# Graph network: first layer, three relational and attention layers, gated fusion

A Trainium2 kernel in raw Bass, and a series of changes to it. Each change is traced through the code, then its result is given.

The kernel runs a first aggregation over 100000 edges and then three layers, each with a relational and an attention branch that are fused, and in the first of the three also gated. GPSIMD gathers source rows into `rows`, VectorE builds one-hot windows and attention scores, ScalarE takes the exponentials and copies PSUM out, and TensorE sums edges into the banks of `RING`. Between layers, TensorE forms node rows in 7 chunks, ScalarE copies them into `rows`, and VectorE splits each row into three bf16 pieces for the next table. Each layer also spreads per-node terms into `er_b` through banks 6 and 7 and zeroes banks 0, 1 and 3 before its sweep. Counting semaphores order the engines, and linkers order dependent steps within VectorE.

## The inputs

The reference program's inputs, by name, type and shape:

~~~text
x: float32 [3125, 128]
src: int32 [100000]
dst: int32 [100000]
edge_type_16: int32 [100000]
edge_weight: float32 [100000]
L0_gnn_W: float32 [128, 128]
L0_gnn_b: float32 [128]
L0_gnn_gamma: float32 [128]
L0_gnn_beta: float32 [128]
L1_gnn_W_rel: float32 [3, 16, 128, 128]
L1_gnn_b_rel: float32 [3, 128]
L1_gnn_W_loop: float32 [3, 128, 128]
L1_gnn_W_gat: float32 [3, 128, 128]
L1_gnn_attn_l: float32 [3, 4, 32]
L1_gnn_attn_r: float32 [3, 4, 32]
L1_gnn_b_gat: float32 [3, 128]
L1_gnn_W_fuse: float32 [256, 128]
L1_gnn_b_fuse: float32 [128]
L1_gnn_W_gate: float32 [129, 128]
L1_gnn_b_gate: float32 [128]
~~~

## The kernel

This version passes the check below. Parts that the changes do not touch are left out, as marked.

~~~python
import numpy as np
import concourse.bass as bass
from concourse import mybir
from contextlib import ExitStack
F32 = mybir.dt.float32
I32 = mybir.dt.int32
BF16 = mybir.dt.bfloat16
F16 = mybir.dt.float16
ALU = mybir.AluOpType
ACT = mybir.ActivationFunctionType
AX = mybir.AxisListType.X
D = 128
N = 3125
E = 100000
R = 16
H = 4
DH = D // H
L = 3
P = 125
TILES = E // P
KT = 4
PASSES = TILES // KT
NP = 5
TS = NP * KT
RING = (0, 1, 2, 0, 1)
SUPERS = PASSES // NP
W = 20
RC = R * W
HC = H * W
CH = 500
CHUNKS = -(-N // CH)
NPAD = CHUNKS * CH
CT = CH // P
CH2 = CT * D
PARTS = 3
SPLIT = D + H
ROW = SPLIT + PARTS * D // 2
SLOTS = TS // CT
LOOPED = (CHUNKS - 1) // 2 * 2
ER_EARLY = 3
LOOPED_ROWS = SLOTS // 2 * 2
SR = 100
SC = E // SR
SK = SC // P
HK = SK // 2
NR = -(-N // W)
FAR = 1.0e30
NONE = -1.0e28
WIDE = 60.0
WEIGHT_LOADS = 13 + 2 * L
EMPTY = 1.0e-37
OUT_PARTS = ((0, 8), (8, 16), (16, N // P))
EPS = 1e-5
SLOPE = 0.2
def spread(ap, dim, n):
    ap = ap.unsqueeze(dim)
    shape = list(ap.shape)
    shape[dim] = n
    return ap.broadcast_to(shape)
def chunks(engine, looped):
    with engine.Fori(0, looped // 2) as two:
        for b in range(2):
            yield engine.snap(two * 2 + b), CT, b
    for c in range(looped, CHUNKS):
        yield c, min(CT, N // P - c * CT), c % 2
def build(nc, x, src, dst, etype, eweight, w0, b0, gamma, beta, wrel, brel, wloop, wgat,
          attnl, attnr, bgat, wfuse, bfuse, wgate, bgate, out, tables, x1_dram, most_dram):
    ctx = ExitStack()
    with ctx:
        def sb(name, shape, dt=F32):
            return ctx.enter_context(nc.sbuf_tensor(name, shape, dt))
        def psum(name, shape):
            return ctx.enter_context(nc.psum_tensor(name, shape, F32))
        def sem(name):
            return ctx.enter_context(nc.semaphore(name))
# ... lines 76 to 89 left out
        GAMMA, BETA, BFUSE, BGATE, WTW, GB, TW = range(7)
        BREL, BGAT = 8, 8 + L
# ... lines 92 to 152 left out
        def S(name):
            if name not in s:
                s[name] = sem(name)
            return s[name]
# ... lines 157 to 159 left out
        WRITES = (-(-CHUNKS // 2), CHUNKS // 2)
# ... lines 161 to 237 left out
        def _(pool):
# ... lines 239 to 252 left out
            def restart(done):
                pool.nop(nofuse=True)
                pool.dma_reset(gather_sems)
                pool.sem_clear(gather_sems)
                pool.sem_inc(S(done), 1)
            for stage_no in range(L + 1):
# ... lines 259 to 286 left out
                with pool.Fori(0, rounds) as j:
                    with pool.Fori(0, SUPERS // 2) as two:
                        for b in range(2):
# ... lines 290 to 292 left out
                            for i in range(NP):
# ... lines 294 to 298 left out
                                for t in range(i * KT, (i + 1) * KT):
# ... lines 300 to 302 left out
                                    ).then_inc(gathered[i], 16)
                    pool.wait_ge(S("passes_done"), ((rounds * stage_no + j) * SUPERS + (SUPERS + 1)) * NP)
                    if stage_no:
                        pool.wait_ge(S("scores_set"), ((rounds * l + j) * SUPERS + SUPERS) * NP)
                    restart("restarted")
                def stage_features(c, tiles, b, n, source, ready, count):
                    pool.wait_ge(S(ready), count)
                    pool.wait_ge(S("rows_major"), n + 1)
                    pool.nop(nofuse=True)
                    nc.gpsimd.tensor_copy(staged[b][:, 0:tiles * P], source[:, bass.ds(c * CH, tiles * P)]
                                          ).then_inc(S("staged"), 1)
# ... lines 314 to 322 left out
                if stage_no < L:
                    nc.gpsimd.memset(acc[:, 0:2, :], 0.0)
                    nc.gpsimd.memset(acc[:, 2, :], EMPTY).then_inc(S("sums_cleared"), 1)
                    pool.wait_ge(S("rows_major"), k0 + CHUNKS + 2)
                    nc.gpsimd.memset(agg_flat[:, :], 0.0).then_inc(S("zeros_set"), 1)
        @block.tensor
        def _(pe):
            def mm(o, a, b, start=True, stop=True):
                return nc.tensor.matmul(o, a, b, start=start, stop=stop)
            pe.wait_ge(S("ident_set"), 1)
# ... lines 333 to 353 left out
            mm(bank[6][:, 0:L], wfuse_sb[:, 0, :], cols[:, BREL:BREL + L], True, False)
            mm(bank[6][:, 0:L], wfuse_sb[:, 1, :], cols[:, BGAT:BGAT + L], False, True).then_inc(S("biases_fused"), 1)
            pe.wait_ge(S("w0_scaled"), 1)
            mm(bank[3][:, D:2 * D], centre[:, 0, :], w0t[:, :]).then_inc(S("w0_folded"), 1)
            mm(bank[7][0:P, 0:D], stage[3][:, D:D + P], stage[4][:, 0:D]).then_inc(S("beta_row"), 1)
            pe.wait_ge(S("loops_kept"), 1)
            for l in range(L):
                m = mm(bank[0][:, l * D:(l + 1) * D], stage[2][:, l * D:(l + 1) * D], wfuse_sb[:, 0, :])
            m.then_inc(S("loops_fused"), 1)
            pe.wait_ge(S("weight_rows"), 1)
            mm(bank[4][:, 0:1], ones[0:SR, :], small[0:SR, 8:9]).then_inc(S("weight_total"), 1)
            pe.wait_ge(S("rounds_set"), 1)
            wide = pe.alloc_register("wide")
            rounds = pe.value_load(rounds_i[0:1, 0:1], min_val=1, max_val=NR)
            def rows_product(n, tiles, b, width, w):
                pe.wait_ge(S("staged"), n + 1)
                pe.wait_ge(S("pair_kept"), n + 1)
                for k in range(tiles):
                    t = mm(pair[b][:, k, 0:width], staged[b][:, k * P:(k + 1) * P], w)
                t.then_inc(S("rows_major"), 1)
            def spread_er(c, tiles, l):
                width = tiles * P + (W if tiles < CT else 0)
                for h in range(H):
                    pe.wait_ge(S("er_kept"), (c + l * CHUNKS) * H + (h + 1))
                    mm(bank[6 + h % 2][0:P, 0:width], wr_b[:, h, :], h_t[:, bass.ds(c * CH, width)]
                       ).then_inc(S("er_major"), 1)
            def project(stage_no, qa):
                pe.wait_ge(S("agg_kept"), qa * NP + 2 * stage_no)
                pe.wait_ge(S("part_ready"), qa + stage_no)
                for r in range(R):
                    mm(bank[4][:, 0:NP * W], wrel_sb[:, r, :], agg[:, :, r * W:(r + 1) * W],
                       r == 0, r == R - 1)
                for h in range(H):
                    m = mm(bank[5][h * DH:(h + 1) * DH, 0:NP * W],
                           wgat_sb[:, stage_no - 1, h * DH:(h + 1) * DH],
                           agg[:, :, RC + h * W:RC + (h + 1) * W])
                m.then_inc(S("projected"), 1)
            for stage_no in range(L + 1):
                if stage_no:
                    pe.wait_ge(wrel_loaded, 16 * stage_no)
                    l = stage_no - 1
                    pe.wait_ge(S("pair_kept"), (stage_no + 1) * CHUNKS + 2)
                    pe.nop(nofuse=True)
                    with pe.Fori(0, ER_EARLY) as c:
                        spread_er(c, CT, l)
                    pe.wait_ge(S("el_max"), stage_no)
                    nc.tensor.transpose(bank[5][0:2 * H, 0:P], small[0:P, 0:2 * H], ident[0:P, 0:P]
                                        ).then_inc(S("el_max_t"), 1)
                    pe.wait_ge(S("el_diag"), stage_no)
                    mm(bank[2][0:P, 0:2 * H], ones[0:2 * H, 0:P], small[0:2 * H, 20:20 + 2 * H]
                       ).then_inc(S("el_max_b"), 1)
                    l = stage_no - 1
                    with pe.Fori(ER_EARLY, CHUNKS - 1) as c:
                        spread_er(c, CT, l)
                    spread_er(CHUNKS - 1, N // P - (CHUNKS - 1) * CT, l)
                    pe.wait_ge(S("el_wide_set"), stage_no)
                    pe.nop(nofuse=True)
                    pe.load(wide, el_wide[0:1, :])
                    with pe.If_eq(wide, 1):
                        pe.wait_ge(S("er_kept"), CHUNKS * H * stage_no + 2)
                        with pe.Fori(0, rounds) as j:
                            with pe.Fori(0, PASSES) as g:
                                pe.wait_ge(S(f"most_cols{l}"), j * PASSES + (g + 2))
                                nc.tensor.transpose(bank[7][0:HC, 0:P], mwin_f[:, 0, :], ident[0:P, 0:P]
                                                    ).then_inc(S(f"most_turned{l}"), 1)
                                pe.wait_ge(S(f"most_spread{l}"), j * PASSES + (g + 1))
                                mm(bank[2][0:H, 0:W], head_of, most_rhs).then_inc(S(f"most_heads{l}"), 1)
                        pe.wait_ge(S(f"most_kept{l}"), rounds * PASSES)
                        pe.wait_ge(S(f"most_restarted{l}"), rounds + 1)
                        pe.nop(nofuse=True)
                    pe.wait_ge(S("zeros_set"), stage_no)
                    for k in (RING[3], RING[4], 3):
                        m = mm(bank[k][:, 0:RC + HC], ones[:, :], agg_flat[:, 0:RC + HC])
                    m.then_inc(S("banks_zeroed"), 1)
                with pe.Fori(0, rounds) as j:
                    pe.wait_ge(S("restarted"), j + (1 if stage_no == 0 else rounds * stage_no + 1))
                    pe.nop(nofuse=True)
                    with pe.Fori(0, SUPERS) as sp_no:
                        q = pe.snap((rounds * stage_no + j) * SUPERS + sp_no)
                        if stage_no == 0:
                            pe.wait_ge(S("hits_set"), q + 1)
                            pe.wait_ge(S("sum_kept"), q + 1)
                            for i in range(NP):
                                pe.wait_ge(gathered[i], (sp_no + 1) * (16 * KT))
# ... lines 438 to 441 left out
                        else:
                            qa = pe.snap((rounds * (stage_no - 1) + j) * SUPERS + sp_no)
                            for i in range(NP):
# ... lines 445 to 447 left out
                                for t in range(KT):
                                    for k in range(PARTS):
                                        c0 = 2 * SPLIT + k * D
                                        mm(bank[RING[i]][:, 0:RC], rows_b[:, i * KT + t, c0:c0 + D],
                                           rel[:, RING[i], t, :], t == 0 and k == 0, t == KT - 1 and k == PARTS - 1)
                                pe.wait_ge(S("weights_set"), qa * NP + (i + 2))
                                for t in range(KT):
                                    mm(bank[RING[i]][:, RC:RC + HC], rows[:, i * KT + t, 0:D],
# ... lines 456 to 466 left out
                if stage_no == 0:
                    for c, tiles, b in chunks(pe, LOOPED):
                        rows_product(c, tiles, b, 2 * D, centre[:, :, :].rearrange("p a d -> p (a d)"))
                    for c in range(CHUNKS):
                        last = min((c + 1) * CT, N // P)
                        pe.wait_ge(S("x1_rows"), 1 + [last <= b for _, b in OUT_PARTS].index(True))
                        if c >= 2:
                            pe.wait_ge(S("h_set"), c - 1)
# ... lines 475 to 478 left out
                else:
# ... lines 480 to 482 left out
                    for c, tiles, b in chunks(pe, LOOPED):
# ... lines 484 to 489 left out
                        pe.wait_ge(S("branches"), n + 1)
                        mm(bank[1][:, 0:width], wfuse_sb[:, 1, :], acc[:, 1, cc], False, True).then_inc(S("fused"), 1)
                    if l == 0:
                        for c, tiles, b in chunks(pe, LOOPED):
# ... lines 494 to 505 left out
        def _(dve):
            v = nc.vector
            def linker(name, base=0):
                n = [0]
                def link(ins):
                    n[0] += 1
                    ins.then_inc(S(name), 1)
                    dve.wait_ge(S(name), base + n[0])
                return link
# ... lines 515 to 534 left out
            for a in range(3):
                for half in range(2):
# ... lines 537 to 539 left out
                    ins = v.tensor_scalar(o, i_, scale[a], None, ALU.mult)
                    ins.then_inc(S("edges_tiled"), 1)
            dve.wait_ge(S("edges_tiled"), 6)
            for k, c in enumerate((0, 1, 4, 5)):
# ... lines 544 to 581 left out
                          ).then_inc(S("folded"), 1)
            dve.wait_ge(S("attn_loaded"), 32)
            for i, o in enumerate((wl, wr)):
                link(v.tensor_tensor(attn_b[i], attn_b[i], wgat_sb[:, :, :].rearrange("p l d -> p (l d)"), ALU.mult))
                ins = v.tensor_reduce(o[:, :, :].rearrange("p l h -> p (l h)"),
                                      attn_b[i].rearrange("p (g j) -> p g j", j=DH), AX, ALU.add)
                link(ins)
            wide = dve.alloc_register("wide")
            rounds = dve.value_load(rounds_i[0:1, 0:1], min_val=1, max_val=NR)
            for n, name in enumerate(("part_kept", "sum_kept", "part_ready", "weights_set", "pair_kept", "er_kept",
                                      "gate_set")):
                v.memset(small[0:1, 120 + n:121 + n], 0.0).then_inc(S(name), 2 if name in ("er_kept", "pair_kept") else 1)
            def add_part(n3, addr, name, base, done):
                lk = linker(name, base)
                for i in range(NP):
                    a = acc[:, 0:n3, bass.ds(addr[i], W)]
                    ins = v.tensor_tensor(a, a, part[:, 0:n3, i * W:(i + 1) * W], ALU.add)
                    if i < NP - 1:
                        lk(ins)
                ins.then_inc(S(done), 1)
            cur = [dve.alloc_register(f"base{i}") for i in range(NP)]
            prev = [dve.alloc_register(f"prev{i}") for i in range(NP)]
            def values(regs):
                return [dve.snap(r_, min_val=0, max_val=N) for r_ in regs]
            def start_round(name, j, keyed):
                nk = 7 if keyed else 3
                lk = linker(name, j * (nk + 1))
                if keyed:
                    dve.wait_ge(S("weights_set"), j * PASSES + 1)
                lk(v.tensor_scalar(base_f, gbase[:, :], float(N), None, ALU.min))
                lk(v.tensor_copy(base_i[:, :, 0:NP], base_f.rearrange("p (s a) -> p s a", a=NP)))
                lk(v.tensor_tensor(ld[:, :].rearrange("p (a b) -> p a b", b=KT),
                                   dst_t[:, :].rearrange("p (a b) -> p a b", b=KT),
                                   spread(gbase[:, :], 2, KT), ALU.subtract))
                if keyed:
                    lk(v.tensor_scalar(relkey[:, :], ld[:, :], -(W - 1) / 2.0, None, ALU.add))
                    lk(v.tensor_tensor(relkey[:, :], relkey[:, :], relkey[:, :], ALU.mult))
                    lk(v.tensor_scalar(relkey[:, :], relkey[:, :], (W / 2.0) ** 2, 1.0e5, ALU.is_gt, ALU.mult))
                    lk(v.tensor_tensor(relkey[:, :], relkey[:, :], ld[:, :], ALU.add))
                    v.tensor_tensor(relkey[:, :], relkey[:, :], ety_t[:, :], ALU.add)
                dve.nop(nofuse=True)
            def end_round(name, j, keyed):
                nk = 7 if keyed else 3
                v.tensor_scalar(gbase[:, :], gbase[:, :], float(W), None, ALU.add).then_inc(S(name), 1)
                dve.wait_ge(S(name), j * (nk + 1) + (nk + 1))
                dve.nop(nofuse=True)
            def find_most(l):
# ... lines 629 to 665 left out
                dve.wait_ge(S(f"most_restarted{l}"), rounds + 1)
                v.memset(small[0:1, 131:132], 0.0).then_inc(S(f"window_used{l}"), 1)
                lk = linker(f"most_end{l}")
                lk(v.memset(most_el, 0.0))
            def sweep(stage_no, exact):
# ... lines 671 to 673 left out
                with dve.Fori(0, rounds) as j:
                    jl = dve.snap(rounds * l + j) if stage_no else j
                    start_round("rounds_layer" if stage_no else "rounds_first", jl, stage_no > 0)
                    if exact:
                        v.memset(small[0:1, 130:131], 0.0).then_inc(S(f"bases_set{l}"), 1)
                    if stage_no:
                        dve.wait_ge(S("er_kept"), CHUNKS * H * stage_no + 2)
                    dve.wait_ge(S("restarted"), j + (1 if stage_no == 0 else rounds * stage_no + 1))
                    dve.nop(nofuse=True)
                    with dve.Fori(0, SUPERS) as sp_no:
# ... lines 684 to 695 left out
                        else:
# ... lines 697 to 700 left out
                            for i in range(NP):
                                g0 = i * KT
                                lk = linker("score_steps", (qa * NP + i) * 3)
                                er_w = er_b[0:P, :, bass.ds(bases[i], W)]
                                dve.wait_ge(gathered[i], (sp_no + 1) * (16 * KT))
                                v.tensor_tensor(raw, spread(far[:, g0:g0 + KT, :], 2, H),
                                                spread(rows[:, g0:g0 + KT, D:D + H], 3, W), ALU.add)
                                most = mwin[:, 0, :, :] if exact else spread(gmx[:, :], 2, W)
                                if exact:
                                    dve.wait_ge(S(f"window_loaded{l}"), ((ql * NP) + (i + 1)) * 16)
                                lk(v.tensor_tensor(mwin[:, 0, :, :], er_w, most, ALU.add))
                                v.tensor_tensor(raw, raw, spread(er_w, 1, KT), ALU.add)
                                lk(v.scalar_tensor_tensor(out=mwin[:, 1, :, :], in0=mwin[:, 0, :, :], scalar=SLOPE,
                                                          in1=mwin[:, 0, :, :], op0=ALU.mult, op1=ALU.max))
                                if exact:
                                    v.memset(small[0:1, 131:132], 0.0).then_inc(S(f"window_used{l}"), 1)
                                dve.wait_ge(S("weights_set"), qa * NP + (i + 1))
                                lk(v.scalar_tensor_tensor(out=score_f, in0=raw_f, scalar=SLOPE, in1=raw_f,
                                                          op0=ALU.mult, op1=ALU.max))
                                v.tensor_tensor(score_f, score_f,
                                                spread(mwin[:, 1, :, :].rearrange("p h w -> p (h w)"), 1, KT),
                                                ALU.subtract).then_inc(S("scores_set"), 1)
                                dve.wait_ge(S("passes_done"), q * NP + (4, 5, 5, 6, 7)[i])
                                for t in range(KT):
                                    ins = v.tensor_scalar(rel[:, RING[i], t, :], iota16[:, :],
                                                          relkey[:, bass.ds(sp_no * TS + (g0 + t), 1)], None,
                                                          ALU.is_equal)
                                ins.then_inc(S("onehots"), 1)
                                if i == 2:
                                    addr = values(prev)
                                    dve.wait_ge(S("part_ready"), qa + (stage_no + 1))
                                    add_part(3, addr, "added", qa * (NP - 1), "part_kept")
                            for a, b in zip(prev, bases):
                                dve.reg_mov(a, b)
                    end_round("rounds_layer" if stage_no else "rounds_first", jl, stage_no > 0)
            for stage_no in range(L + 1):
                l = stage_no - 1
                if stage_no:
                    lk = linker("largest_el", (stage_no - 1) * 5)
                    dve.wait_ge(S("el_kept"), CHUNKS * stage_no)
                    els = el_all[:, 0:N // P, :].rearrange("p n h -> p h n")
                    v.tensor_reduce(small[0:P, 0:H], els, AX, ALU.max)
                    lk(v.tensor_reduce(small[0:P, 8:8 + H], els, AX, ALU.min))
                    v.tensor_scalar(small[0:P, H:2 * H], small[0:P, 8:8 + H], -1.0, None, ALU.mult
                                    ).then_inc(S("el_max"), 1)
                    dve.wait_ge(S("el_max_t"), stage_no)
                    lk(v.tensor_reduce(small[0:2 * H, 16:17], bank[5][0:2 * H, 0:P], AX, ALU.max))
                    v.tensor_scalar(small[0:2 * H, 20:20 + 2 * H], ident[0:2 * H, 0:2 * H], small[0:2 * H, 16:17],
                                    None, ALU.mult).then_inc(S("el_diag"), 1)
                    dve.wait_ge(S("el_max_b"), stage_no)
                    lk(v.tensor_copy(gmx[:, :], bank[2][0:P, 0:H]))
                    lk(v.tensor_tensor(small[0:P, 30:30 + H], gmx[:, :], bank[2][0:P, H:2 * H], ALU.add))
                    lk(v.tensor_reduce(small[0:P, 35:36], small[0:P, 30:30 + H], AX, ALU.max))
                    v.tensor_scalar(el_wide[0:P, :], small[0:P, 35:36], WIDE, None, ALU.is_gt
                                    ).then_inc(S("el_wide_set"), 1)
                    dve.wait_ge(S("sums_cleared"), stage_no)
                    dve.wait_ge(S("el_wide_set"), stage_no)
                    dve.nop(nofuse=True)
                    for r_ in prev:
                        dve.reg_mov(r_, 0)
                    dve.load(wide, el_wide[0:1, :])
                    with dve.If_eq(wide, 1):
                        find_most(l)
                if stage_no:
                    with dve.If_eq(wide, 1):
# ... lines 766 to 770 left out
                if stage_no:
                    qe = dve.snap(rounds * (SUPERS * stage_no))
                    addr = values(prev)
                    dve.wait_ge(S("part_ready"), qe + (stage_no + 1))
                    add_part(3, addr, "added_last", l * (NP - 1), "part_kept")
                lr = min(stage_no, L - 1)
                v.tensor_copy(row_w[:, D:SPLIT], wl[:, lr, :])
                v.tensor_copy(wr_b[:, :, :], spread(wr[:, lr, :], 2, P)).then_inc(S("sums_ready"), 1)
                def squares_sum(c, tiles, n):
                    dve.wait_ge(S("squared"), n + 1)
                    v.tensor_reduce(var[:, 0, bass.ds(c * CT, tiles)],
                                    squares[:, bass.ds(c * CH2, tiles * D)].rearrange("p (k d) -> p k d", d=D),
                                    AX, ALU.add).then_inc(S("var_set"), 1)
                def deviation(n):
                    v.tensor_scalar(var[:, 1, 0:N // P], var[:, 0, 0:N // P], 1.0 / D, None, ALU.mult).then_inc(S("var_mean"), 1)
                    dve.wait_ge(S("deviation"), n + 1)
                    v.reciprocal(var[:, 2, 0:N // P], var[:, 2, 0:N // P]).then_inc(S("var_inverse"), 1)
                    dve.wait_ge(S("var_inverse"), n + 1)
                per_node = lambda k, a=0, b=N // P: spread(var[:, k, a:b], 2, D)
                if stage_no == 0:
# ... lines 791 to 793 left out
                    deviation(0)
                    dve.wait_ge(S("pair_kept"), CHUNKS + 2)
                    lk = linker("residual_steps")
                    lk(v.tensor_tensor(normed_rows, normed_rows, per_node(2), ALU.mult))
                    lk(v.tensor_tensor(normed_rows, normed_rows, x_rows, ALU.add))
                    lk(v.tensor_reduce(var[:, 0, 0:N // P], normed_rows, AX, ALU.add))
                    lk(v.tensor_scalar(var[:, 1, 0:N // P], var[:, 0, 0:N // P], 1.0 / D, None, ALU.mult))
                    v.tensor_tensor(normed_rows, normed_rows, per_node(1), ALU.subtract).then_inc(S("x1_centred"), 1)
                    dve.wait_ge(S("x1_squared"), 1)
                    lk(v.tensor_reduce(var[:, 0, 0:N // P], squares_rows, AX, ALU.add))
# ... lines 804 to 807 left out
                else:
# ... lines 809 to 815 left out
                    if stage_no in (1, L):
                        if stage_no == L:
                            dve.wait_ge(S("x1_back"), 16)
                        for c, tiles, b in chunks(dve, LOOPED):
# ... lines 820 to 825 left out
                            else:
                                ins = v.tensor_tensor(h_t[:, cc], h_t[:, cc], er_b[:, 0, cc], ALU.add)
                            ins.then_inc(S("h_changed"), 1)
                if stage_no < L:
                    k0 = stage_no * CHUNKS
                    for c, tiles, b in chunks(dve, LOOPED_ROWS):
                        slot = bass.ds((c % SLOTS if isinstance(c, int) else c) * CT, tiles)
                        full = rows[:, slot, 0:D]
                        piece = [rows_b[:, slot, 2 * SPLIT + k * D:2 * SPLIT + (k + 1) * D] for k in range(PARTS)]
                        left = rest[:, 0:tiles, :]
                        lk = linker("piece_steps", (c + k0) * 3)
                        dve.wait_ge(S("pair_kept"), c + (k0 + CHUNKS + 3))
                        lk(v.tensor_copy(piece[0], full))
                        v.tensor_copy(el_all[:, bass.ds(c * CT, tiles), :], rows[:, slot, D:SPLIT]
                                      ).then_inc(S("el_kept"), 1)
                        lk(v.tensor_tensor(left, full, piece[0], ALU.subtract))
                        lk(v.tensor_copy(piece[1], left))
                        v.tensor_tensor(piece[2], left, piece[1], ALU.subtract).then_inc(S("table_rows"), 1)
                else:
                    for c, tiles, b in chunks(dve, LOOPED):
                        squares_sum(c, tiles, c + CHUNKS)
                    dve.wait_ge(S("var_set"), 2 * CHUNKS)
                    deviation(2)
                    for a, b in OUT_PARTS:
                        v.tensor_tensor(normed_rows[:, a:b, :], normed_rows[:, a:b, :], per_node(2, a, b), ALU.mult
                                        ).then_inc(S("out_rows"), 1)
        @block.scalar
        def _(act):
# ... lines 854 to 858 left out
            def centred_kept(c, tiles, b, part_no):
                a_.activation(squares[:, bass.ds(c * CH2, tiles * D)].rearrange("p (k d) -> p k d", d=D),
                              pair[b][:, 0:tiles, 0:D], ACT.Square).then_inc(S("squared"), 1)
                a_.activation(normed[:, bass.ds(c * CH2, tiles * D)].rearrange("p (k d) -> p k d", d=D),
                              pair[b][:, 0:tiles, part_no * D:(part_no + 1) * D], ACT.Copy).then_inc(S("pair_kept"), 1)
            def deviation(n):
                act.wait_ge(S("var_mean"), n + 1)
                a_.activation(var[:, 2, 0:N // P], var[:, 1, 0:N // P], ACT.Sqrt, bias=eps[0:P, 0:1]).then_inc(S("deviation"), 1)
            def keep_agg(i, q):
                act.wait_ge(S("passes_done"), q * NP + (i + (NP + 1)))
                a_.activation(agg[:, i, :], bank[RING[i]][:, 0:RC + HC], ACT.Copy).then_inc(S("agg_kept"), 1)
            def keep_den(qa, stage_no):
                act.wait_ge(S("part_kept"), qa + stage_no)
                for h in range(H):
                    den = bank[3][h * DH:(h + 1) * DH, 0:NP * HC].rearrange("p (i g w) -> p i g w", g=H, w=W)
                    ins = a_.activation(part[h * DH:(h + 1) * DH, 2, :].rearrange("p (i w) -> p i w", w=W),
                                        den[:, :, h, :], ACT.Copy)
                ins.then_inc(S("den_kept"), 1)
            def keep_part(qa, stage_no):
                act.wait_ge(S("projected"), qa + stage_no)
                a_.activation(part[:, 0, :], bank[4][:, 0:NP * W], ACT.Copy)
                a_.activation(part[:, 1, :], bank[5][:, 0:NP * W], ACT.Copy).then_inc(S("part_ready"), 1)
            for stage_no in range(L + 1):
                if stage_no:
                    a_.activation(small[:, 150:151], eps[:, 0:1], ACT.Exp)
                    for c, tiles, b in chunks(act, LOOPED):
                        width = tiles * P + (W if tiles < CT else 0)
                        for h in range(H):
                            act.wait_ge(S("er_major"), (c + (stage_no - 1) * CHUNKS) * H + (h + 1))
                            a_.activation(er_b[0:P, h, bass.ds(c * CH, width)], bank[6 + h % 2][0:P, 0:width], ACT.Copy
                                          ).then_inc(S("er_kept"), 1)
                    act.wait_ge(S("banks_zeroed"), stage_no)
                with act.Fori(0, rounds) as j:
                    with act.Fori(0, SUPERS) as sp_no:
                        q = act.snap((rounds * stage_no + j) * SUPERS + sp_no)
                        if stage_no == 0:
                            act.wait_ge(S("passes_done"), (q + 2) * NP)
                            a_.activation(part[:, 0, :], bank[0][:, 0:NP * W], ACT.Copy).then_inc(S("sum_ready"), 1)
                        else:
                            qa = act.snap((rounds * (stage_no - 1) + j) * SUPERS + sp_no)
                            def exponent(i):
                                act.wait_ge(S("scores_set"), qa * NP + (i + 1))
                                a_.activation(wts[:, RING[i], :, :], score_f, ACT.Exp
                                              ).then_inc(S("weights_set"), 1)
                            keep_agg(3, q - 1)
                            exponent(0)
# ... lines 905 to 921 left out
                if stage_no == 0:
# ... lines 923 to 926 left out
                    act.wait_ge(S("x1_centred"), 1)
                    a_.activation(squares_rows, normed_rows, ACT.Square).then_inc(S("x1_squared"), 1)
                    deviation(1)
                    for c in range(CHUNKS):
# ... lines 931 to 951 left out
                            a_.activation(acc[:, 2, bass.ds(c * CH, width)], bank[2][:, 0:width], ACT.Sigmoid,
                                          bias=cols[:, GB:GB + 1]).then_inc(S("gate_set"), 1)
                k0 = (stage_no + 1) * CHUNKS
                for c, tiles, b in chunks(act, LOOPED_ROWS):
                    if stage_no < L and isinstance(c, int) and c >= SLOTS:
                        act.wait_ge(table_written[(c - SLOTS) % 2], 16 * (stage_no * WRITES[(c - SLOTS) % 2] + 1))
                    act.wait_ge(S("rows_major"), c + (k0 + 3))
                    if stage_no < L:
                        slot = bass.ds((c % SLOTS if isinstance(c, int) else c) * CT, tiles)
                        a_.activation(rows[:, slot, 0:SPLIT], pair[b][:, 0:tiles, 0:SPLIT], ACT.Copy
                                      ).then_inc(S("pair_kept"), 1)
                    else:
                        centred_kept(c, tiles, b, 0)
                if stage_no == L:
                    deviation(2)
NAMES = ["x", "src", "dst", "edge_type_16", "edge_weight", "L0_gnn_W", "L0_gnn_b", "L0_gnn_gamma", "L0_gnn_beta",
         "L1_gnn_W_rel", "L1_gnn_b_rel", "L1_gnn_W_loop", "L1_gnn_W_gat", "L1_gnn_attn_l", "L1_gnn_attn_r",
         "L1_gnn_b_gat", "L1_gnn_W_fuse", "L1_gnn_b_fuse", "L1_gnn_W_gate", "L1_gnn_b_gate"]
def kernel(**inputs):
# ... lines 971 to 974 left out
    for name in NAMES:
        a = np.ascontiguousarray(inputs[name])
        arrays[f"in_{name}"] = a
        args.append(nc.dram_tensor(f"in_{name}", a.shape, mybir.dt.from_np(a.dtype), kind="ExternalInput").ap())
    out = nc.dram_tensor("out_x", (N, D), F32, kind="ExternalOutput").ap()
    tables = [nc.dram_tensor(f"table{l}", (N, ROW), F32, kind="Internal").ap() for l in range(L)]
    x1_dram = nc.dram_tensor("x1_t", (D, NPAD), F32, kind="Internal").ap()
    most_dram = nc.dram_tensor("most_el", (H, NPAD), F32, kind="Internal").ap()
# ... lines 983 to 985 left out
~~~

## The check

Each version is built for the chip and then run in the instruction-level simulator with its race detector on. The run must end, and the outputs must be finite and agree with the reference within bounds. A version can fail by a data race (a PSUM bank conflict among them), a semaphore race, a deadlock, NaN or inf, wrong values, a read of memory that it has not written, or a refusal by the build. The simulator fills memory that was never written with NaN and refuses most reads of bytes that still belong to an earlier tile.

## Change 1, to the kernel above

~~~diff
--- before.py
+++ after.py
@@ -37,7 +37,7 @@
 ROW = SPLIT + PARTS * D // 2
 SLOTS = TS // CT
 LOOPED = (CHUNKS - 1) // 2 * 2
-ER_EARLY = 3
+ER_EARLY = 2
 LOOPED_ROWS = SLOTS // 2 * 2
 SR = 100
 SC = E // SR
@@ -833,14 +833,14 @@
                         full = rows[:, slot, 0:D]
                         piece = [rows_b[:, slot, 2 * SPLIT + k * D:2 * SPLIT + (k + 1) * D] for k in range(PARTS)]
                         left = rest[:, 0:tiles, :]
-                        lk = linker("piece_steps", (c + k0) * 3)
+                        lk = linker("piece_steps", (c + k0) * 2)
                         dve.wait_ge(S("pair_kept"), c + (k0 + CHUNKS + 3))
-                        lk(v.tensor_copy(piece[0], full))
+                        lk(v.tensor_tensor(left, full, piece[0], ALU.subtract))
                         v.tensor_copy(el_all[:, bass.ds(c * CT, tiles), :], rows[:, slot, D:SPLIT]
                                       ).then_inc(S("el_kept"), 1)
-                        lk(v.tensor_tensor(left, full, piece[0], ALU.subtract))
                         lk(v.tensor_copy(piece[1], left))
                         v.tensor_tensor(piece[2], left, piece[1], ALU.subtract).then_inc(S("table_rows"), 1)
+                        dve.wait_ge(S("table_rows"), c + (k0 + 1))
                 else:
                     for c, tiles, b in chunks(dve, LOOPED):
                         squares_sum(c, tiles, c + CHUNKS)
~~~

The change sets `ER_EARLY` to 2, removes VectorE's copy of `full` into `piece[0]`, moves the first subtract ahead of the `el_all` copy, bases `piece_steps` on two links per chunk, and ends each chunk with a wait on `table_rows`. Two things are to be checked: whether `piece[0]` holds the current chunk's rounded rows when the subtract reads it, and whether `rest` is rewritten only after the previous chunk's last read.

`piece[0]` is `rows_b[:, slot, 264:392]`, since `2 * SPLIT` is 264. In chunk 0 of stage 0 VectorE waits for `pair_kept` at `c + (k0 + CHUNKS + 3)`, which is 10. The ScalarE activation that raises it writes `rows[:, slot, 0:SPLIT]`: 132 floats, or bf16 columns 0 to 263, ending just before `piece[0]`. The diff takes out `lk(v.tensor_copy(piece[0], full))`, which filled columns 264 to 391. Stage 0's gathers cannot have brought them, because a table row gets its pieces from this very loop, which has not yet finished a chunk. The subtract therefore reads columns of `rows` that hold nothing.

`rest` is written by the first subtract and last read by the subtract into `piece[2]`, which raises `table_rows` once per chunk. The closing wait asks for `c + (k0 + 1)`, 1 to 7 in stage 0, so the next chunk rewrites `rest` only after that read. This place holds, but the first subtract of stage 0 already reads unwritten memory.

Verdict: it reads memory that it has not written, or goes out of bounds.

Result: the version read memory that it had not written, or went out of bounds.

~~~text
RuntimeError: Attempt to read data for sbuf tensor rows (id: 39) accessed memory that's uninitialized
~~~

## Change 2, to the kernel above

~~~diff
--- before.py
+++ after.py
@@ -37,7 +37,7 @@
 ROW = SPLIT + PARTS * D // 2
 SLOTS = TS // CT
 LOOPED = (CHUNKS - 1) // 2 * 2
-ER_EARLY = 3
+ER_EARLY = 2
 LOOPED_ROWS = SLOTS // 2 * 2
 SR = 100
 SC = E // SR
@@ -833,12 +833,11 @@
                         full = rows[:, slot, 0:D]
                         piece = [rows_b[:, slot, 2 * SPLIT + k * D:2 * SPLIT + (k + 1) * D] for k in range(PARTS)]
                         left = rest[:, 0:tiles, :]
-                        lk = linker("piece_steps", (c + k0) * 3)
+                        lk = linker("piece_steps", (c + k0) * 2)
                         dve.wait_ge(S("pair_kept"), c + (k0 + CHUNKS + 3))
-                        lk(v.tensor_copy(piece[0], full))
+                        lk(v.tensor_tensor(left, full, piece[0], ALU.subtract))
                         v.tensor_copy(el_all[:, bass.ds(c * CT, tiles), :], rows[:, slot, D:SPLIT]
                                       ).then_inc(S("el_kept"), 1)
-                        lk(v.tensor_tensor(left, full, piece[0], ALU.subtract))
                         lk(v.tensor_copy(piece[1], left))
                         v.tensor_tensor(piece[2], left, piece[1], ALU.subtract).then_inc(S("table_rows"), 1)
                 else:
@@ -958,6 +957,7 @@
                     act.wait_ge(S("rows_major"), c + (k0 + 3))
                     if stage_no < L:
                         slot = bass.ds((c % SLOTS if isinstance(c, int) else c) * CT, tiles)
+                        a_.activation(rows_b[:, slot, 2 * SPLIT:2 * SPLIT + D], pair[b][:, 0:tiles, 0:D], ACT.Copy)
                         a_.activation(rows[:, slot, 0:SPLIT], pair[b][:, 0:tiles, 0:SPLIT], ACT.Copy
                                       ).then_inc(S("pair_kept"), 1)
                     else:
~~~

The change sets `ER_EARLY` to 2, moves the write of `piece[0]` from VectorE to a ScalarE activation reading `pair[b]`, and bases `piece_steps` on two links per chunk. Two things are to be checked: whether `pair_kept` covers ScalarE's write of `piece[0]` before the subtract reads it, and whether each chunk's subtract into `rest` is ordered after the previous chunk's read of `rest` for `piece[2]`.

ScalarE issues the activation into `rows_b[:, slot, 2 * SPLIT:2 * SPLIT + D]` directly before the one into `rows[:, slot, 0:SPLIT]`, and the second raises `pair_kept`. ScalarE's queue is strict FIFO, and VectorE waits for `c + (k0 + CHUNKS + 3)`, 10 for chunk 0 of stage 0, before its subtract. `piece[0]` is written by then.

`left` is the same part of `rest` in every full chunk. Chunk 0's links, `piece_steps` 1 and 2, stand on the first subtract and on the copy into `piece[1]`. The last subtract reads `left` after both, raises only `table_rows`, and VectorE waits for nothing on it. Chunk 1 then waits for `pair_kept` at 11, which ScalarE raises after `rows_major`, not after that subtract, and its first instruction writes `left`.

The Trainium skill, "VectorE: DVE Perf Modes", says that an instruction which is not held can start before the one in front has finished. Queue order is no fence here, so chunk 1's write of `rest` races with chunk 0's read.

Verdict: it fails with a data race.

Result: the version failed with a data race.

~~~text
RaceCondition: Single-core race (core 0)
WRITE(att) without proper synchronization with prior op READ(att) which is DVE instruction #328, but this WRITE is only synchronized with DVE instructions through #327.
Prior Instruction I-3717 : DVE TensorTensor out=[dt.bfloat16@rows_set:R[DVE_tmp_3722][[12960, 125], [648, 4], [1, 128]]] in=[dt.float32@att_set:[[640, 125], [1, 512]], dt.bfloat16@rows_set:R[DVE_tmp_3712][[12960, 125], [648, 4], [1, 128]]] op=AluOpType.subtract  update:S[table_rows]++1
Current Instruction I-3727 : DVE TensorTensor out=[dt.float32@att_set:[[640, 125], [1, 512]]] in=[dt.float32@rows_set:R[DVE_tmp_3736][[6480, 125], [324, 4], [1, 128]], dt.bfloat16@rows_set:R[DVE_tmp_3744][[12960, 125], [648, 4], [1, 128]]] op=AluOpType.subtract  update:S[piece_steps]++1
~~~

## Change 3, to the kernel above

~~~diff
--- before.py
+++ after.py
@@ -422,9 +422,7 @@
                         pe.wait_ge(S(f"most_restarted{l}"), rounds + 1)
                         pe.nop(nofuse=True)
                     pe.wait_ge(S("zeros_set"), stage_no)
-                    for k in (RING[3], RING[4], 3):
-                        m = mm(bank[k][:, 0:RC + HC], ones[:, :], agg_flat[:, 0:RC + HC])
-                    m.then_inc(S("banks_zeroed"), 1)
+                    pe.wait_ge(S("banks_zeroed"), stage_no)
                 with pe.Fori(0, rounds) as j:
                     pe.wait_ge(S("restarted"), j + (1 if stage_no == 0 else rounds * stage_no + 1))
                     pe.nop(nofuse=True)
@@ -753,6 +751,9 @@
                     lk(v.tensor_reduce(small[0:P, 35:36], small[0:P, 30:30 + H], AX, ALU.max))
                     v.tensor_scalar(el_wide[0:P, :], small[0:P, 35:36], WIDE, None, ALU.is_gt
                                     ).then_inc(S("el_wide_set"), 1)
+                    for k in (RING[3], RING[4], 3):
+                        ins = v.memset(bank[k][:, 0:RC + HC], 0.0)
+                    ins.then_inc(S("banks_zeroed"), 1)
                     dve.wait_ge(S("sums_cleared"), stage_no)
                     dve.wait_ge(S("el_wide_set"), stage_no)
                     dve.nop(nofuse=True)
@@ -833,14 +834,14 @@
                         full = rows[:, slot, 0:D]
                         piece = [rows_b[:, slot, 2 * SPLIT + k * D:2 * SPLIT + (k + 1) * D] for k in range(PARTS)]
                         left = rest[:, 0:tiles, :]
-                        lk = linker("piece_steps", (c + k0) * 3)
+                        lk = linker("piece_steps", (c + k0) * 2)
                         dve.wait_ge(S("pair_kept"), c + (k0 + CHUNKS + 3))
-                        lk(v.tensor_copy(piece[0], full))
+                        lk(v.tensor_tensor(left, full, piece[0], ALU.subtract))
                         v.tensor_copy(el_all[:, bass.ds(c * CT, tiles), :], rows[:, slot, D:SPLIT]
                                       ).then_inc(S("el_kept"), 1)
-                        lk(v.tensor_tensor(left, full, piece[0], ALU.subtract))
                         lk(v.tensor_copy(piece[1], left))
                         v.tensor_tensor(piece[2], left, piece[1], ALU.subtract).then_inc(S("table_rows"), 1)
+                        dve.wait_ge(S("table_rows"), c + (k0 + 1))
                 else:
                     for c, tiles, b in chunks(dve, LOOPED):
                         squares_sum(c, tiles, c + CHUNKS)
@@ -888,6 +889,7 @@
                             a_.activation(er_b[0:P, h, bass.ds(c * CH, width)], bank[6 + h % 2][0:P, 0:width], ACT.Copy
                                           ).then_inc(S("er_kept"), 1)
                     act.wait_ge(S("banks_zeroed"), stage_no)
+                    act.wait_ge(S("zeros_set"), stage_no)
                 with act.Fori(0, rounds) as j:
                     with act.Fori(0, SUPERS) as sp_no:
                         q = act.snap((rounds * stage_no + j) * SUPERS + sp_no)
@@ -958,6 +960,7 @@
                     act.wait_ge(S("rows_major"), c + (k0 + 3))
                     if stage_no < L:
                         slot = bass.ds((c % SLOTS if isinstance(c, int) else c) * CT, tiles)
+                        a_.activation(rows_b[:, slot, 2 * SPLIT:2 * SPLIT + D], pair[b][:, 0:tiles, 0:D], ACT.Copy)
                         a_.activation(rows[:, slot, 0:SPLIT], pair[b][:, 0:tiles, 0:SPLIT], ACT.Copy
                                       ).then_inc(S("pair_kept"), 1)
                     else:
~~~

The change zeroes three banks by VectorE memsets instead of matmuls, has ScalarE write `piece[0]`, relinks the row-splitting steps, and adds waits on `banks_zeroed`, `zeros_set` and `table_rows`. Two things are to be checked: whether the memsets fall after every earlier access to those banks and before the next, and whether `pair_kept` and `table_rows` order all accesses to `piece[0]` and `rest`.

VectorE reaches the memsets after `dve.wait_ge(S("el_max_b"), stage_no)`. TensorE raises that on a matmul behind its previous stage, and matmuls complete in program order (the Trainium skill, "TensorE: Matmul & The Clock Gate"), so its writes to banks 0, 1 and 3 are done. ScalarE's reads of them precede its row activations, the last of which VectorE awaited: chunk 6 asks `pair_kept` for 16 before stage 1. Up to the sweep, `spread_er` uses banks 6 and 7. TensorE and ScalarE then wait for `banks_zeroed`, raised once per stage by the third memset. `zeros_set` separately puts GPSIMD's clearing of `agg_flat` before `keep_agg`. The memsets are ordered on both sides.

ScalarE writes `piece[0]` before the activation that raises `pair_kept`, on a FIFO queue, and the subtract waits for that count. TensorE's sweep reads of those columns lie before the `rows_major` increment that ScalarE awaits first. Chunks 5 and 6 reuse slots 0 and 1 only after `table_written`. `rest` is last read by the subtract raising `table_rows`; the closing wait, 1 to 7 in stage 0, precedes each rewrite. Both buffers are ordered.

Verdict: it passes the check.

Result: the version passed the check.

## Change 4, to the kernel above

~~~diff
--- before.py
+++ after.py
@@ -37,7 +37,7 @@
 ROW = SPLIT + PARTS * D // 2
 SLOTS = TS // CT
 LOOPED = (CHUNKS - 1) // 2 * 2
-ER_EARLY = 3
+ER_EARLY = 2
 LOOPED_ROWS = SLOTS // 2 * 2
 SR = 100
 SC = E // SR
@@ -833,14 +833,14 @@
                         full = rows[:, slot, 0:D]
                         piece = [rows_b[:, slot, 2 * SPLIT + k * D:2 * SPLIT + (k + 1) * D] for k in range(PARTS)]
                         left = rest[:, 0:tiles, :]
-                        lk = linker("piece_steps", (c + k0) * 3)
+                        lk = linker("piece_steps", (c + k0) * 2)
                         dve.wait_ge(S("pair_kept"), c + (k0 + CHUNKS + 3))
-                        lk(v.tensor_copy(piece[0], full))
+                        lk(v.tensor_tensor(left, full, piece[0], ALU.subtract))
                         v.tensor_copy(el_all[:, bass.ds(c * CT, tiles), :], rows[:, slot, D:SPLIT]
                                       ).then_inc(S("el_kept"), 1)
-                        lk(v.tensor_tensor(left, full, piece[0], ALU.subtract))
                         lk(v.tensor_copy(piece[1], left))
                         v.tensor_tensor(piece[2], left, piece[1], ALU.subtract).then_inc(S("table_rows"), 1)
+                        dve.wait_ge(S("table_rows"), c + (k0 + 1))
                 else:
                     for c, tiles, b in chunks(dve, LOOPED):
                         squares_sum(c, tiles, c + CHUNKS)
@@ -958,6 +958,7 @@
                     act.wait_ge(S("rows_major"), c + (k0 + 3))
                     if stage_no < L:
                         slot = bass.ds((c % SLOTS if isinstance(c, int) else c) * CT, tiles)
+                        a_.activation(rows_b[:, slot, 2 * SPLIT:2 * SPLIT + D], pair[b][:, 0:tiles, 0:D], ACT.Copy)
                         a_.activation(rows[:, slot, 0:SPLIT], pair[b][:, 0:tiles, 0:SPLIT], ACT.Copy
                                       ).then_inc(S("pair_kept"), 1)
                     else:
~~~

The change sets `ER_EARLY` to 2, has ScalarE write `piece[0]` from `pair[b]` instead of VectorE copying `full`, bases `piece_steps` on two links per chunk, and adds a closing wait on `table_rows`. Two things are to be checked: whether the `pair_kept` increment on the second activation covers the write of `piece[0]`, and whether the `table_rows` count orders each reuse of `rest`.

ScalarE's two activations read the same `pair[b]`: the first rounds columns 0 to 127 to bf16 in `piece[0]`, the second copies 132 columns to `rows` and raises `pair_kept`. The Trainium skill, "PSUM — Partial Sum Buffer", gives ScalarE a strict FIFO queue and engine increments at completion. VectorE's wait for `c + (k0 + CHUNKS + 3)`, 10 to 16 in stage 0, thus covers both writes, and `left` is the remainder of the same values. TensorE's sweep reads of those columns lie before its `rows_major` increment, which ScalarE awaits first. For chunks 5 and 6, which reuse slots 0 and 1, ScalarE also awaits `table_written` before both activations.

The chain now has two links, on the subtract into `left` and the copy into `piece[1]`, matching `(c + k0) * 2`. The last reader of `left` raises `table_rows` once per chunk, and VectorE waits for `c + (k0 + 1)`: 1 to 7, 8 to 14, 15 to 21. Each rewrite of `rest` comes after that read.

`ER_EARLY` at 2 gives TensorE chunks 0 and 1, then 2 to 5, then 6, so each is still spread once and in order.

Verdict: it passes the check.

Result: the version passed the check.

## Change 5, on top of change 3

~~~diff
--- before.py
+++ after.py
@@ -422,7 +422,9 @@
                         pe.wait_ge(S(f"most_restarted{l}"), rounds + 1)
                         pe.nop(nofuse=True)
                     pe.wait_ge(S("zeros_set"), stage_no)
-                    pe.wait_ge(S("banks_zeroed"), stage_no)
+                    for k in (RING[3], RING[4], 3):
+                        m = mm(bank[k][:, 0:RC + HC], ones[:, :], agg_flat[:, 0:RC + HC])
+                    m.then_inc(S("banks_zeroed"), 1)
                 with pe.Fori(0, rounds) as j:
                     pe.wait_ge(S("restarted"), j + (1 if stage_no == 0 else rounds * stage_no + 1))
                     pe.nop(nofuse=True)
~~~

The change replaces TensorE's wait on `banks_zeroed` with three matmuls of `agg_flat` into banks `RING[3]`, `RING[4]` and 3 that increment `banks_zeroed`, beside VectorE's memsets of the same banks. Two things are to be checked: whether the memsets and the matmuls on each bank are ordered, and whether ScalarE's wait for `banks_zeroed` at `stage_no` implies that both sets of writes have finished.

In the version it starts from, VectorE raises `el_wide_set`, then clears banks 0, 1 and 3 and raises `banks_zeroed` on the third memset. TensorE waits for `el_wide_set` at `stage_no` before it loads `wide`. With `wide` at 0 its next wait is `pe.wait_ge(S("zeros_set"), stage_no)`, a count from GPSIMD. The diff takes away the wait that stood on a count behind the memsets and puts a matmul into bank 0 there. `el_wide_set` lies before the memset of bank 0 and `zeros_set` says nothing of VectorE's memsets, so both engines can be in bank 0, partitions 0 to 127, together. PSUM does not arbitrate such a pair.

`banks_zeroed` now grows by two per stage, one from each engine, while ScalarE asks for 1 in stage 1 and 2 in stage 2. One set alone opens the first wait, and stage 1's two open the second. That is another fault, but it needs both engines' increments, each behind one of the clashing writes, so the conflict over bank 0 comes first.

Verdict: it fails with a data race.

Result: the version failed with a data race.

~~~text
PsumBankConflict: PSUM bank conflict (core 0): PE WRITE(banks) and the earlier DVE WRITE(banks) both use PSUM bank 0, partitions 0-31, and nothing orders them: the earlier instruction is DVE instruction #362 and engine PE is only synchronized with DVE instructions through #361. Two engines may not access one 2048-byte PSUM bank within the same 32-partition quadrant at the same time, reads included and whether or not their bytes overlap (here partitions 0-127 on DVE and 0-127 on PE): the bank is one single-ported RAM per partition and the hardware does not arbitrate. On trn2 the NEFF runs to completion and NRT reports TRAINIUM_NC_ERROR_TYPE_PSUM_COLLISION (NRT_EXEC_COMPLETED_WITH_ERR, code 1004), a colliding read can return corrupted data and a colliding Activation or DVE write is mostly dropped; measured for every pairing of a PE write, an Activation read or write and a DVE read or write in one block, clean across quadrants and across banks. Order the two with a semaphore wait, or put them on different banks. (neuron-cc's scheduler fences such pairs, in a pass concourse does not run; Tile serializes the accesses to each PSUM bank.)
[cut]
~~~
